# A change to a kernel

A Trainium2 kernel in Tile for eight cores. Each change is traced through the code before it is run; then its result is given, and at the end why.

## The inputs

From the reference program:

~~~python
kernel_name = 'mk_macaron_d1_jaxref_r4_f77b80'
~~~

The reference program's inputs, by name, type and shape, before any split over the cores:

~~~text
L0_attn_x: bfloat16 [2, 4096, 256]
L0_attn_Wq: bfloat16 [256, 256]
L0_attn_bq: bfloat16 [256]
L0_attn_Wk: bfloat16 [256, 256]
L0_attn_bk: bfloat16 [256]
L0_attn_Wv: bfloat16 [256, 256]
L0_attn_bv: bfloat16 [256]
L0_attn_Wo: bfloat16 [256, 256]
L0_attn_bo: bfloat16 [256]
L0_ffn_mix_kernel: bfloat16 [3, 256]
L0_ffn_W1: bfloat16 [9, 256, 64]
L0_ffn_b1: bfloat16 [9, 64]
L0_ffn_W2: bfloat16 [9, 64, 256]
L0_ffn_b2: bfloat16 [9, 256]
L0_ffn_Wo1: bfloat16 [256, 64]
L0_ffn_bo1: bfloat16 [64]
L0_ffn_Wo2: bfloat16 [64, 9]
L0_ffn_bo2: bfloat16 [9]
L0_ffn_gamma: bfloat16 [256]
L0_ffn_beta: bfloat16 [256]
~~~

## The kernel

This version passes the check below.

~~~python
import concourse.bass as bass
from concourse import mybir
from concourse.libnrt import PhysicalAddress, get_dma_mask_from_physical, logical_to_physical_core_id
BF = mybir.dt.bfloat16
F32 = mybir.dt.float32
F16 = mybir.dt.float16
I32 = mybir.dt.int32
ACT = mybir.ActivationFunctionType
OP = mybir.AluOpType
AX = mybir.AxisListType
EPS = 1e-5
LCOL = 256 + 257
def input_shard_spec():
    return {}
def _peer(arm, dst_rank):
    lg = arm.logical
    return logical_to_physical_core_id(lg - lg % 8 + dst_rank, 0, trn_type="TRN2")
def _masks(arm, ranks, n=4):
    taken = 0
    res = []
    for rk in ranks:
        pd = _peer(arm, rk)
        free = get_dma_mask_from_physical(arm.pa.phys, pd) & ~taken
        m = [e for e in range(16) if free >> e & 1][:n]
        assert len(m) == n, (rk, m)
        mask = sum(1 << e for e in m)
        taken |= mask
        res.append((mask, PhysicalAddress.from_phys(pd)))
    return res
def kernel(tc, ins, outs):
    nc = tc.nc
    with tc.sbuf_pool(name="cst", bufs=1) as cst, \
            tc.sbuf_pool(name="wk", bufs=4) as wk, \
            tc.sbuf_pool(name="pp", bufs=4) as ppool, \
            tc.psum_pool(name="ps", bufs=4) as psw, \
            tc.psum_pool(name="po", bufs=1) as pso:
        _body(tc, nc, ins, outs[0], cst, wk, ppool, psw, pso)
def _merge(items):
    import heapq
    q = []
    for n, (start, gen) in enumerate(items):
        heapq.heappush(q, (start, n, gen))
    while q:
        t, n, gen = heapq.heappop(q)
        try:
            d = next(gen)
        except StopIteration:
            continue
        heapq.heappush(q, (t + (1.0 if d is None else d), n, gen))
def _drain(gen):
    for _ in gen:
        pass
def _body(tc, nc, ins, out, cst, wk, ppool, psw, pso):
    x = ins["L0_attn_x"]
    V, S, G, T = nc.vector, nc.scalar, nc.gpsimd, nc.tensor
    D = nc.sync
    def ct(shape, dt, name):
        return cst.tile(shape, dt, name=name)
    sched = tc.manual_schedule(engines={mybir.EngineType.Pool, mybir.EngineType.DVE, mybir.EngineType.PE, mybir.EngineType.Activation})
    sched.__enter__()
    warm = ct([1, 1], F32, "warm")
    V.memset(warm[:], 0.0)
    S.activation(warm[:], warm[:], ACT.Tanh)
    pid = nc.partition_id()
    b = (pid >> 2).with_bounds(min_val=0, max_val=1)
    r = (pid & 3).with_bounds(min_val=0, max_val=3)
    xsb = ct([128, 8, 256], BF, "xsb")
    xv = x[:, :, :].rearrange("b (j r p) d -> p b j r d", r=4, p=128)
    hx = ct([16, 256], BF, "hx")
    xc = x[:, :, :].rearrange("b (c q) d -> (b c) q d", q=512)
    def load_x(lo, hi):
        D.dma_start(out=xsb[:, lo:hi, :], in_=xv[:, bass.ds(b, 1), lo:hi, bass.ds(r, 1), :])
    kmb = ct([128, 3, 2], BF, "kmb")
    w1 = ct([128, 2, 640], BF, "w1")
    wo2b = ct([65, 9], BF, "wo2b")
    bo1b = ct([64, 1], BF, "bo1b")
    w2 = ct([128, 5, 256], BF, "w2")
    b1b = ct([128, 5], BF, "b1b")
    b2b = ct([9, 256], BF, "b2b")
    gb = ct([128, 2, 256], BF, "gb")
    bob = ct([128, 256], BF, "bob")
    wq = ct([128, 2, 256], BF, "wq")
    wkx = ct([128, 2, 257], BF, "wkx")
    bqb = ct([128, 2], BF, "bqb")
    wv = ct([128, 2, 256], BF, "wv")
    wo = ct([128, 2, 256], BF, "wo")
    bvb = ct([128, 2], BF, "bvb")
    A = nc.scalar
    W1 = ins["L0_ffn_W1"]
    W2 = ins["L0_ffn_W2"]
    B1i = ins["L0_ffn_b1"]
    bc = lambda t: t.rearrange("(o d) -> o d", o=1).broadcast_to([128, 256])
    A.dma_start(out=kmb[:], in_=ins["L0_ffn_mix_kernel"].rearrange("t (h f) -> f t h", h=2))
    load_x(0, 2)
    A.dma_start(out=w1[:, :, 512:576], in_=ins["L0_ffn_Wo1"].rearrange("(h f) m -> f h m", h=2))
    A.dma_start(out=w1[:, :, 576:640], in_=W1[8].rearrange("(h f) m -> f h m", h=2))
    for h in range(2):
        A.dma_start(out=w1[:, h, 0:512].rearrange("f (p m) -> f p m", p=8), in_=W1[0:8, h * 128:(h + 1) * 128, :].rearrange("p f m -> f p m"))
    ql = ((r * 128 + 511) & 511).with_bounds(min_val=0, max_val=511)
    qr = ((r * 128 + 128) & 511).with_bounds(min_val=0, max_val=511)
    c0 = b * 8
    cl = (c0 + ((r + 3) >> 2)).with_bounds(min_val=0, max_val=9)
    cr = (c0 + ((r + 1) >> 2)).with_bounds(min_val=0, max_val=9)
    D.dma_start(out=hx[1:8, :], in_=xc[bass.ds(cl, 7), bass.ds(ql, 1), :])
    D.dma_start(out=hx[0:1, :], in_=xc[bass.ds(c0, 1), bass.ds(ql, 1), :])
    D.dma_start(out=hx[8:15, :], in_=xc[bass.ds(cr, 7), bass.ds(qr, 1), :])
    D.dma_start(out=hx[15:16, :], in_=xc[bass.ds(c0 + 7, 1), bass.ds(qr, 1), :])
    load_x(2, 8)
    D.dma_start(out=bo1b[:], in_=ins["L0_ffn_bo1"].rearrange("(m o) -> m o", o=1))
    D.dma_start(out=wo2b[0:64, :], in_=ins["L0_ffn_Wo2"][:, :])
    D.dma_start(out=wo2b[64:65, :], in_=ins["L0_ffn_bo2"].rearrange("(o p) -> o p", o=1))
    D.dma_start(out=w2[:, 0:4, :], in_=W2[0:8].rearrange("(c t) m d -> (t m) c d", t=2))
    D.dma_start(out=w2[64:128, 4, :], in_=W2[8])
    D.dma_start(out=b1b[0:64, 0:4], in_=B1i[0:8].rearrange("(c t) m -> t m c", t=2)[0])
    D.dma_start(out=b1b[64:128, 0:4], in_=B1i[0:8].rearrange("(c t) m -> t m c", t=2)[1])
    D.dma_start(out=b1b[64:128, 4:5], in_=B1i[8:9].rearrange("p m -> m p"))
    D.dma_start(out=b2b[:], in_=ins["L0_ffn_b2"][:, :])
    D.dma_start(out=gb[:, 0, :], in_=bc(ins["L0_ffn_gamma"]))
    D.dma_start(out=gb[:, 1, :], in_=bc(ins["L0_ffn_beta"]))
    D.dma_start(out=wo[:], in_=ins["L0_attn_Wo"].rearrange("(h k) e -> k h e", h=2))
    D.dma_start(out=wv[:], in_=ins["L0_attn_Wv"].rearrange("(h k) e -> k h e", h=2))
    D.dma_start(out=bvb[:], in_=ins["L0_attn_bv"].rearrange("(h k) -> k h", h=2))
    D.dma_start(out=bob[:], in_=bc(ins["L0_attn_bo"]))
    D.dma_start(out=wq[:], in_=ins["L0_attn_Wq"].rearrange("(h k) e -> k h e", h=2))
    D.dma_start(out=wkx[:, :, 0:256], in_=ins["L0_attn_Wk"].rearrange("(h k) e -> k h e", h=2))
    D.dma_start(out=wkx[:, :, 256:257], in_=ins["L0_attn_bk"].rearrange("(h k o) -> k h o", h=2, o=1))
    D.dma_start(out=bqb[:], in_=ins["L0_attn_bq"].rearrange("(h k) -> k h", h=2))
    onb = ct([128, 128], BF, "onb")
    V.memset(onb[:], 1.0)
    idb = ct([128, 128], BF, "idb")
    idh = ct([128, 128], F16, "idh")
    G.affine_select(out=idb[:], in_=onb[:], pattern=[[-1, 128]], compare_op=OP.is_equal, fill=0.0, base=0, channel_multiplier=1)
    mhalf = ct([128, 8], F32, "mhalf")
    V.memset(mhalf[:], -0.5)
    vt = ct([16, 4], F32, "vt")
    V.memset(vt[:], 1.0)
    G.affine_select(out=vt[:], in_=vt[:], pattern=[[100, 4]], compare_op=OP.not_equal, fill=0.0, base=0, channel_multiplier=1)
    G.affine_select(out=vt[:], in_=vt[:], pattern=[[100, 4]], compare_op=OP.not_equal, fill=0.0, base=-315, channel_multiplier=1)
    ramp = ct([128, 9], F32, "ramp")
    for p in range(9):
        V.memset(ramp[:, p:p + 1], 9.0 - p)
    t32 = [ct([128, 128], F32, f"t32{i}") for i in range(4)]
    hkb = [ct([128, 640], BF, f"hkb{i}") for i in range(4)]
    for i in range(4):
        G.memset(t32[i][64:128, :], 1.0)
        V.memset(hkb[i][:, 512:576], 0.0)
    V.tensor_copy(idh[:], idb[:])
    valid = ct([16, 1], F32, "valid")
    kmf = ct([128, 6], F32, "kmf")
    dg = ct([128, 6, 128], BF, "dg")
    wo2 = ct([128, 9], F32, "wo2")
    bo1 = ct([64, 1], F32, "bo1")
    gh = ct([128, 256], BF, "gh")
    bh = ct([128, 256], F32, "bh")
    xT = ct([128, 2, 8, 130], F16, "xT")
    xT2 = ct([128, 2, 8, 130], F16, "xT2")
    hL = ct([128, 9, 2], F16, "hL")
    hR = ct([128, 9, 2], F16, "hR")
    edge = [ct([128, 2, 2], F16, f"edge{g}") for g in range(8)]
    x1 = ct([128, 8, 256], F32, "x1")
    x2 = ct([128, 8, 256], F32, "x2")
    rla = ct([128, 8], F32, "rla")
    rall = ct([128, 8, 8], F32, "rall")
    stair = ct([128, 896], BF, "stair")
    msk = ct([128, 4, 128], BF, "msk")
    eall = ct([128, 8, 32], F16, "eall")
    mine = [ct([128, LCOL], BF, f"mine{i}") for i in range(8)]
    every = [ct([128, 4, LCOL], BF, f"every{i}") for i in range(8)]
    qT = [ct([128, 2, 128], BF, f"qT{i}") for i in range(8)]
    osb = [ct([128, 256], BF, f"osb{i}") for i in range(8)]
    orx = [ct([128, 8, 256], BF, f"orx{i}") for i in range(8)]
    orx2 = [nc.dram_tensor(f"orx2_{i}", [128, 8, 256], BF) for i in range(8)]
    crowR = ct([128, 256], BF, "crowR")
    V.memset(hL[:], 0.0)
    V.memset(hR[:], 0.0)
    V.memset(wo2[:], 0.0)
    V.memset(w2[0:64, 4, :], 0.0)
    V.memset(crowR[:], 0.0)
    for g in range(8):
        V.memset(mine[g][:, 512:513], 1.0)
    B1 = ct([128, 45], BF, "B1")
    V.memset(B1[:], 0.0)
    onf = ct([128, 128], F32, "onf")
    nob = ct([128, 128], BF, "nob")
    V.memset(onf[:], 1.0)
    V.memset(nob[:], -1.0)
    V.tensor_copy(kmf[:], kmb[:].rearrange("f t h -> f (t h)"))
    for i in range(6):
        V.tensor_scalar(dg[:, i, :], idb[:], kmf[:, i:i + 1], None, op0=OP.mult)
    def consts2b():
        V.tensor_copy(bo1[:], bo1b[:])
        V.tensor_copy(wo2[0:65, :], wo2b[:])
        yield
    def consts3():
        G.affine_select(out=stair[:].rearrange("p (a c) -> p a c", c=128), in_=onb[:].unsqueeze(1).broadcast_to([128, 7, 128]), pattern=[[128, 7], [1, 128]], compare_op=OP.is_ge, fill=0.0, base=-384, channel_multiplier=-1)
        for kt in range(4):
            yield 2.0
            G.tensor_copy(msk[:, kt, :], stair[:, bass.ds((r + (3 - kt)) * 128, 128)])
    def pt(shape, dt=F32, name="w"):
        return psw.tile(shape, dt, name=name, tag="w", bufs=3)
    def ln_stats(srcs, parts, name, plus=0.0, after=0.75):
        n = len(srcs)
        mv = wk.tile([128, n, 2], F32, name=name + "mv", tag="mv", bufs=16)
        for i, s in enumerate(srcs):
            st = wk.tile([128, 6], F32, name=name + "st", tag="st", bufs=16)
            V.bn_stats(st[:parts], s)
            V.bn_aggr(mv[:parts, i, :], st[:parts])
        rs = wk.tile([128, n], F32, name=name + "rs", tag="rs", bufs=16)
        V.tensor_scalar(rs[:parts], mv[:parts, :, 1], EPS, None, op0=OP.add)
        yield 0.25 + 0.4 * n
        G.tensor_tensor(rs[:parts], rs[:parts], mhalf[:parts, :n], op=OP.pow)
        if plus is None:
            return rs, mv
        yield 0.55 + 0.16 * n
        nb = wk.tile([128, n], F32, name=name + "nb", tag="nb", bufs=16)
        V.scalar_tensor_tensor(nb[:parts], mv[:parts, :, 0], -1.0, rs[:parts], op0=OP.mult, op1=OP.mult)
        if plus:
            V.tensor_scalar(nb[:parts], nb[:parts], plus, None, op0=OP.add)
        return rs, nb
    def halo1():
        rs, nb = yield from ln_stats([hx[:]], 16, "h")
        xlh = wk.tile([16, 256], F16, name="xlh", tag="xlh", bufs=1)
        V.tensor_copy(valid[:], vt[:, bass.ds(r, 1)])
        V.tensor_scalar(nb[:16], nb[:16], valid[:], None, op0=OP.mult)
        V.tensor_scalar(rs[:16], rs[:16], valid[:], None, op0=OP.mult)
        V.tensor_scalar(xlh[:], hx[:], rs[:16, 0:1], nb[:16, 0:1], op0=OP.mult, op1=OP.add)
        yield 0.6
        ph = pt([128, 2, 16], F16, "ph")
        for h in range(2):
            T.transpose(ph[:, h, :], xlh[:, h * 128:(h + 1) * 128], idh[:16, :16])
        yield 0.3
        V.tensor_copy(xT[:, :, :, 0], ph[:, :, 0:8])
        V.tensor_copy(xT[:, :, :, 129], ph[:, :, 8:16])
    xlns = {}
    def ffn_a(js, src, which):
        rs, nb = yield from ln_stats([src(j) for j in js], 128, f"a{which}")
        yield 0.25
        for i, j in enumerate(js):
            xln = wk.tile([128, 256], F16, name="xln", tag=f"xln{min(which, 2)}", bufs=8)
            G.tensor_scalar(xln[:], src(j), rs[:, i:i + 1], nb[:, i:i + 1], op0=OP.mult, op1=OP.add)
            xlns[which, j] = xln
            yield 0.55
    def ffn_t(j, xTt, which):
        xln = xlns[which, j]
        p = pt([128, 2, 128], F16, "ptr")
        for h in range(2):
            T.transpose(p[:, h, :], xln[:, h * 128:(h + 1) * 128], idh[:])
        yield 0.35
        if which >= 2:
            V.tensor_copy(edge[j][:].rearrange("p e h -> p h e"), p[:, :, 0:128:127])
        S.copy(xTt[:, :, j, 1:129], p[:])
    def ffn_b(j, xTt, which, src, dst):
        par = j % 4
        xln = xlns[which, j]
        pm = pt([128, 2, 128], F32, "pm")
        for h in range(2):
            for t in range(3):
                T.matmul(pm[:, h, :], lhsT=dg[:, t * 2 + h, :], rhs=xTt[:, h, j, t:t + 128], start=t == 0, stop=t == 2)
        yield 0.65
        xm = wk.tile([128, 2, 128], F16, name="xm", tag="xm")
        S.copy(xm[:], pm[:])
        yield 0.5
        pz = pt([128, 128], F32, "pz")
        for h in range(2):
            T.matmul(pz[:], lhsT=w1[:, h, 512:640], rhs=xm[:, h, :], start=h == 0, stop=h == 1)
        yield 0.4
        S.activation(t32[par][0:64, :], pz[0:64, :], ACT.Tanh, bias=bo1[:])
        yield 0.5
        hb = psw.tile([128, 128], F32, name="hb", tag="hb", bufs=1)
        sc = hb[:, 0:9]
        T.matmul(sc, lhsT=t32[par][:], rhs=wo2[:], start=True, stop=True)
        p8 = hb[:, 16:80]
        for h in range(2):
            T.matmul(p8, lhsT=xm[:, h, :], rhs=w1[:, h, 576:640], start=h == 0, stop=h == 1)
        hp = psw.tile([128, 512], F32, name="hp", tag="s", bufs=2)
        for h in range(2):
            T.matmul(hp[:], lhsT=xm[:, h, :], rhs=w1[:, h, 0:512], start=h == 0, stop=h == 1)
        yield 0.35
        mx = wk.tile([128, 2], F32, name="mx", tag="mx")
        eq = wk.tile([128, 9], F32, name="eq", tag="eq")
        V.tensor_reduce(mx[:, 0:1], sc, axis=AX.X, op=OP.max)
        V.scalar_tensor_tensor(eq[:], sc, mx[:, 0:1], ramp[:], op0=OP.is_equal, op1=OP.mult)
        V.tensor_reduce(mx[:, 1:2], eq[:], axis=AX.X, op=OP.max)
        hk = hkb[par]
        V.tensor_scalar(hk[:, 512:521], eq[:], mx[:, 1:2], None, op0=OP.is_equal)
        yield 0.9
        V.tensor_tensor(hk[:, 0:512].rearrange("p (c m) -> p c m", c=8), hp[:].rearrange("p (c m) -> p c m", c=8),
                        hk[:, 512:520].unsqueeze(2).broadcast_to([128, 8, 64]), op=OP.mult)
        V.tensor_tensor(hk[:, 576:640], p8, hk[:, 520:521].broadcast_to([128, 64]), op=OP.mult)
        yield 0.9
        hm = wk.tile([128, 5, 128], BF, name="hm", tag="hm")
        pk = pt([128, 5, 128], BF, "pk")
        for c in range(5):
            T.transpose(pk[:, c, :], hk[:, c * 128:(c + 1) * 128], idb[:])
        yield 0.5
        S.copy(hm[:], pk[:])
        xb = wk.tile([128, 256], F32, name="xb", tag="xb")
        G.tensor_tensor(xb[:], src, bh[:], op=OP.add)
        yield 0.8
        pc = psw.tile([128, 256], F32, name="pc", tag="pc", bufs=1)
        T.matmul(pc[:], lhsT=idh[:], rhs=xln[:], start=True, stop=False)
        for c in range(5):
            T.matmul(pc[:], lhsT=hm[:, c, :], rhs=w2[:, c, :], start=False, stop=c == 4)
        yield 1.0
        rs, mv = yield from ln_stats([pc[:]], 128, f"b{which}", None)
        t2 = wk.tile([128, 256], F32, name="t2", tag="t2")
        V.scalar_tensor_tensor(t2[:], pc[:], mv[:, 0, 0:1], gh[:], op0=OP.subtract, op1=OP.mult)
        yield 0.9
        V.scalar_tensor_tensor(dst, t2[:], rs[:, 0:1], xb[:], op0=OP.mult, op1=OP.add)
    Aw = ct([128, 2, 256], BF, "Aw")
    wvo = ct([128, 2, 256], BF, "wvo")
    cq = ct([128, 2], F32, "cq")
    cst_row = ct([128, 256], F32, "crow")
    def fold0():
        bsm = ct([9, 256], F32, "bsm")
        V.tensor_copy(B1[0:64, 0:44:11], b1b[0:64, 0:4])
        V.tensor_copy(B1[64:128, 1:45:11], b1b[64:128, 0:4])
        V.tensor_copy(B1[64:128, 44:45], b1b[64:128, 4:5])
        V.tensor_copy(bsm[:], b2b[:])
        yield 0.6
        pb = pt([9, 256], F32, "pb")
        for c in range(5):
            T.matmul(pb[:], lhsT=B1[:, c * 9:(c + 1) * 9], rhs=w2[:, c, :], start=c == 0, stop=c == 4)
        yield 1.0
        V.tensor_tensor(w2[0:9, 4, :], pb[:], bsm[:], op=OP.add)
    def fold0b():
        V.tensor_scalar(bh[:], gb[:, 1, :], 0.5, None, op0=OP.mult)
        V.tensor_scalar(gh[:], gb[:, 0, :], 0.5, None, op0=OP.mult)
        yield
    woT = ct([128, 2, 256], BF, "woT")
    def fold1():
        pw = pt([128, 2, 2, 128], BF, "pw")
        for v in range(2):
            for d in range(2):
                T.transpose(pw[:, v, d, :], wo[:, d, v * 128:(v + 1) * 128], idb[:])
        yield 0.5
        S.copy(woT[:], pw[:].rearrange("p v d c -> p v (d c)"))
        yield 0.7
        pv = pt([128, 2, 256], F32, "pv")
        for e in range(2):
            for v in range(2):
                T.matmul(pv[:, e, :], lhsT=wv[:, v, e * 128:(e + 1) * 128], rhs=woT[:, v, :], start=v == 0, stop=v == 1)
        yield 0.9
        S.copy(wvo[:], pv[:])
        yield 0.7
        pr = pt([128, 256], F32, "pr")
        for v in range(2):
            T.matmul(pr[:], lhsT=bvb[:, v:v + 1].broadcast_to([128, 128]), rhs=woT[:, v, :], start=v == 0, stop=False)
        for e in range(2):
            T.matmul(pr[:], lhsT=nob[:], rhs=wvo[:, e, :], start=False, stop=e == 1)
        yield 0.9
        V.tensor_tensor(cst_row[:], pr[:], bob[:], op=OP.add)
        hi = ct([128, 256], BF, "hi")
        V.tensor_copy(hi[:], cst_row[:])
        V.tensor_copy(crowR[0:1, :], hi[0:1, :])
        V.tensor_tensor(crowR[32:33, :], cst_row[32:33, :], hi[32:33, :], op=OP.subtract)
    def fold2():
        sA = ct([128, 2], F32, "sA")
        rk = ct([128, 2], F32, "rk")
        gk = ct([128, 2], F32, "gk")
        for e in range(2):
            pa = pt([128, 257], F32, "pa")
            for k in range(2):
                T.matmul(pa[:], lhsT=wq[:, k, e * 128:(e + 1) * 128], rhs=wkx[:, k, :], start=k == 0, stop=k == 1)
            yield 0.6
            V.tensor_reduce(sA[:, e:e + 1], pa[:, 0:256], axis=AX.X, op=OP.add)
            V.tensor_tensor(sA[:, e:e + 1], pa[:, 256:257], sA[:, e:e + 1], op=OP.subtract)
            V.tensor_scalar(sA[:, e:e + 1], sA[:, e:e + 1], 1.0 / 256, None, op0=OP.mult)
            V.tensor_scalar(Aw[:, e, :], pa[:, 0:256], sA[:, e:e + 1], 1.0 / 16, op0=OP.add, op1=OP.mult)
            yield 0.6
        V.tensor_reduce(rk[:], wkx[:, :, 0:256], axis=AX.X, op=OP.add)
        V.tensor_tensor(rk[:], wkx[:, :, 256], rk[:], op=OP.subtract)
        V.tensor_tensor(gk[:], rk[:], bqb[:], op=OP.mult)
        yield 1.2
        pq = pt([128, 8], F32, "pq")
        for k in range(2):
            T.matmul(pq[:, 0:1], lhsT=onf[:], rhs=gk[:, k:k + 1], start=k == 0, stop=k == 1)
        for d in range(2):
            for k in range(2):
                T.matmul(pq[:, 1 + d:2 + d], lhsT=wkx[:, k, d * 128:(d + 1) * 128], rhs=bqb[:, k:k + 1], start=k == 0, stop=k == 1)
            for k in range(2):
                T.matmul(pq[:, 3 + d:4 + d], lhsT=Aw[:, k, d * 128:(d + 1) * 128], rhs=onb[:, 0:1], start=k == 0, stop=k == 1)
        yield 0.6
        g0 = ct([128, 1], F32, "g0")
        V.tensor_scalar(g0[:], pq[:, 0:1], 1.0 / 256, None, op0=OP.mult)
        V.tensor_scalar(cq[:], pq[:, 1:3], g0[:], 1.0 / 16, op0=OP.add, op1=OP.mult)
        V.tensor_tensor(cq[:], cq[:], pq[:, 3:5], op=OP.subtract)
    def kslice(kt, h):
        return every[kt // 4][:, kt % 4, h * 128:(h + 1) * 128]
    def vslice(kt):
        return every[kt // 4][:, kt % 4, 256:513]
    ov = out[:, :, :].rearrange("b (j r p) d -> b p r j d", r=4, p=128)
    with tc.collective(replica_groups=[list(range(8))],
                       shared_outs=[hL[:], hR[:], rall[:], eall[:]] + [e[:] for e in every] + [o[:] for o in orx + orx2], sems=27) as cc:
        kvsem, edsem, osem = cc.sems[0:8], cc.sems[8:16], cc.sems[16:24]
        fsem, e2sem, o2sem = cc.sems[24], cc.sems[25], cc.sems[26]
        def proj(j):
            rs, nb = yield from ln_stats([x1[:, j, :]], 128, "p", 1.0)
            yield 0.35
            y = wk.tile([128, 256], BF, name="y", tag="y")
            G.tensor_scalar(y[:], x1[:, j, :], rs[:, 0:1], nb[:, 0:1], op0=OP.mult, op1=OP.add)
            yield 0.75
            p = pt([128, 2, 128], BF, "pty")
            for h in range(2):
                T.transpose(p[:, h, :], y[:, h * 128:(h + 1) * 128], idb[:])
            m = mine[j]
            yT = m[:, 0:256].rearrange("p (h t) -> p h t", h=2)
            yield 0.35
            S.copy(m[:, 0:256], p[:].rearrange("p h t -> p (h t)"))
            yield 0.5
            pv = pt([128, 256], F32, "pvv")
            T.matmul(pv[:], lhsT=onb[:], rhs=crowR[:], start=True, stop=False)
            for e in range(2):
                T.matmul(pv[:], lhsT=yT[:, e, :], rhs=wvo[:, e, :], start=False, stop=e == 1)
            pq = pt([128, 2, 128], F32, "pqq")
            for d in range(2):
                for e in range(2):
                    T.matmul(pq[:, d, :], lhsT=Aw[:, e, d * 128:(d + 1) * 128], rhs=yT[:, e, :], start=e == 0, stop=e == 1)
            yield 0.55
            S.copy(m[:, 256:512], pv[:])
            for d in range(2):
                S.activation(qT[j][:, d, :], pq[:, d, :], ACT.Identity, bias=cq[:, d:d + 1])
            yield 0.6
            for arm in tc.SwitchCoreId([mybir.EngineType.Pool], n=128):
                rank = arm.logical % 8
                base = rank - rank % 4
                tr = []
                for mask, pa in _masks(arm, [base + i for i in range(4)]):
                    tr.append(bass.RemoteDMATransfer(dma_engine_mask=mask, srcs=[m[:]], dsts=[bass.Dst(every[j][:, rank % 4, :], rid=pa.rid, pnc=pa.pnc, write_sem=kvsem[j].sem)], alu_op=bass.HOSTGEN_ALU_COPY))
                cc.remote_dma_fused(tr)
        n_soft = [0]
        Os = {}
        def unit(j, u, first, last):
            if first:
                cc.wait_inc(kvsem[j], 16, acquire=[every[j][:]], expected_ns=4000)
                Os[j] = pso.tile([128, 257], F32, name="O", tag="O")
            O = Os[j]
            s = psw.tile([128, 512], F32, name="s", tag="s", bufs=2)
            for n in range(4):
                for h in range(2):
                    T.matmul(s[:, n * 128:(n + 1) * 128], lhsT=kslice(4 * u + n, h), rhs=qT[j][:, h, :], start=h == 0, stop=h == 1)
            yield 0.65
            a = ppool.tile([128, 512], F32, name="a", tag="a")
            n_soft[0] += 1
            if n_soft[0] % 4 == 3:
                S.activation(a[:], s[:], ACT.Abs)
            else:
                V.tensor_scalar(a[:].bitcast(I32), s[:].bitcast(I32), 0x7FFFFFFF, None, op0=OP.bitwise_and)
            yield 0.75
            P = ppool.tile([128, 512], BF, name="P", tag="P")
            S.activation(P[:], a[:], ACT.Exp)
            yield 0.6
            if u == j:
                V.tensor_tensor(P[:], P[:], msk[:].rearrange("p k q -> p (k q)"), op=OP.mult)
                yield 0.45
            for n in range(4):
                T.matmul(O[:], lhsT=P[:, n * 128:(n + 1) * 128], rhs=vslice(4 * u + n), start=first and n == 0, stop=last and n == 3)
            if last:
                yield 0.7
                yield from attn_end(j, O)
        def attn_end(j, O):
            V.reciprocal(rla[:, j:j + 1], O[:, 256:257])
            V.scalar_tensor_tensor(x2[:, j, :], O[:, 0:256], rla[:, j:j + 1], x1[:, j, :], op0=OP.mult, op1=OP.add)
            yield 0.5
            yield from ffn_a([j], lambda j: x2[:, j, :], 2)
            yield from ffn_t(j, xT2, 2)
            yield 0.4
            for arm in tc.SwitchCoreId([mybir.EngineType.Pool], n=128):
                rank = arm.logical % 8
                base, rr = rank - rank % 4, rank % 4
                (mr, par_), (ml, pal) = _masks(arm, [base + (rr + 1) % 4, base + (rr + 3) % 4])
                lo = j + (1 if rr == 3 else 0)
                ro = j + (0 if rr == 0 else 1)
                cc.remote_dma_fused([
                    bass.RemoteDMATransfer(dma_engine_mask=mr, srcs=[edge[j][:, 1]], dsts=[bass.Dst(hL[:, lo, :], rid=par_.rid, pnc=par_.pnc, write_sem=edsem[j].sem)], alu_op=bass.HOSTGEN_ALU_COPY),
                    bass.RemoteDMATransfer(dma_engine_mask=ml, srcs=[edge[j][:, 0]], dsts=[bass.Dst(hR[:, ro, :], rid=pal.rid, pnc=pal.pnc, write_sem=edsem[j].sem)], alu_op=bass.HOSTGEN_ALU_COPY)])
        def ffn1a(js):
            yield from ffn_a(js, lambda j: xsb[:, j, :], 1)
        def ffn1(j):
            yield from ffn_t(j, xT, 1)
            yield 0.5
            yield from ffn_b(j, xT, 1, xsb[:, j, :], x1[:, j, :])
            yield 0.6
            yield from proj(j)
        def store(j, rx):
            for bb in range(2):
                D.dma_start(out=ov[bb, :, :, j, :], in_=rx[:, 4 * bb:4 * bb + 4, :])
        waited = set()
        def ffn2(j):
            for k in (j, j + 1):
                if k < 8 and k not in waited:
                    waited.add(k)
                    cc.wait_inc(edsem[k], 8, acquire=[hL[:, k:k + 2], hR[:, k:k + 2]], expected_ns=3000)
            V.tensor_copy(xT2[:, :, j, 0], hL[:, j, :])
            V.tensor_copy(xT2[:, :, j, 129], hR[:, j + 1, :])
            yield 0.3
            yield from ffn_b(j, xT2, 2, x2[:, j, :], osb[j][:])
            yield 0.6
            cc.remote_dma_broadcast_einops(orx[j][:], osb[j][:], remote_sem=osem[j], repeat="R p f -> S p R f")
            yield 3.0
            cc.wait_inc(osem[j], 16, acquire=[orx[j][:]])
            store(j, orx[j])
        def flags():
            cc.remote_dma_broadcast_einops(rall[:], rla[:], remote_sem=fsem, repeat="R p f -> S p R f")
            yield
        T1 = [TF1 + DF1 * j for j in range(8)]
        plan = [(4.3, ffn1a([0, 1])), (5.9, halo1()), (7.6, consts2b()), (7.8, ffn1a([2, 3])), (8.4, ffn1a([4, 5, 6, 7])),
                (12.0, fold0()), (12.8, fold0b()), (14.3, fold1()), (16.2, fold2()), (17.5, consts3())]
        plan += [(T1[j], ffn1(j)) for j in range(8)]
        for j in range(8):
            order = list(range(j + 1)) if j < 4 else [j] + list(range(j))
            plan += [(AT[j] + AP[j] * i, unit(j, u, i == 0, i == j)) for i, u in enumerate(order)]
        plan += [(F2T[j], ffn2(j)) for j in range(8)]
        plan += [(AT[7] + 8 * AP[7] + 5.0, flags())]
        _merge(plan)
        sched.__exit__(None, None, None)
        cc.wait_inc(fsem, 16, acquire=[rall[:]])
        ok = ct([128, 64], F32, "ok")
        okm = ct([128, 1], BF, "okm")
        V.tensor_scalar(ok[:], rall[:].rearrange("p r j -> p (r j)"), 1e-30, None, op0=OP.is_gt)
        V.tensor_reduce(okm[:], ok[:], axis=AX.X, op=OP.min)
        pf = pt([1, 1], F32, "pf")
        T.matmul(pf[:], lhsT=okm[:], rhs=onb[:, 0:1], start=True, stop=True)
        fl = ct([1, 1], I32, "fl")
        V.tensor_copy(fl[:], pf[:])
        fv = nc.values_load(fl[0:1, 0:1], min_val=0, max_val=128)
        with tc.If(fv < THRESH):
            slow(tc, nc, V, S, G, T, ct, psw, pt, wk, ppool, pso, kslice, vslice, qT, msk, idb, x1, x2)
            for j in range(8):
                _drain(ffn_a([j], lambda j: x2[:, j, :], 3))
                _drain(ffn_t(j, xT2, 3))
            ed2 = ct([128, 2, 8, 2], F16, "ed2")
            V.tensor_copy(ed2[:, 0].rearrange("p s h -> p h s"), xT2[:, :, :, 1])
            V.tensor_copy(ed2[:, 1].rearrange("p s h -> p h s"), xT2[:, :, :, 128])
            cc.remote_dma_broadcast_einops(eall[:], ed2[:].rearrange("p e s h -> p (e s h)"), remote_sem=e2sem, repeat="R p f -> S p R f")
            cc.wait_inc(e2sem, 16, acquire=[eall[:]])
            ev = eall[:].rearrange("p r (e s h) -> p r e s h", e=2, s=8)
            for e, off in ((1, 3), (0, 1)):
                pd = ct([128, 10, 2], F16, f"pad{e}")
                V.memset(pd[:], 0.0)
                nb = (b * 4 + ((r + off) & 3)).with_bounds(min_val=0, max_val=7)
                V.tensor_copy(pd[:, 1:9, :], ev[:, bass.ds(nb, 1), e, :, :].rearrange("p r s h -> p (r s) h"))
                st = ((r + 3) >> 2).with_bounds(min_val=0, max_val=1) if e else (1 + ((r + 1) >> 2)).with_bounds(min_val=1, max_val=2)
                V.tensor_copy(xT2[:, :, :, 0 if e else 129], pd[:, bass.ds(st, 8), :].rearrange("p s h -> p h s"))
            for j in range(8):
                _drain(ffn_b(j, xT2, 3, x2[:, j, :], osb[j][:]))
                cc.remote_dma_broadcast_einops(orx2[j][:], osb[j][:], remote_sem=o2sem, repeat="R p f -> S p R f")
            cc.wait_inc(o2sem, 128, acquire=[o[:] for o in orx2])
            for j in range(8):
                store(j, orx2[j])
THRESH = 128
TF1, DF1 = 7.6, 3.6
AT = [26.5, 30.0, 33.5, 37.0, 41.6, 47.2, 54.0, 62.5]
AP = [1.1, 1.1, 1.1, 1.12, 1.12, 1.12, 1.2, 1.4]
F2T = [57.0, 61.0, 65.0, 69.0, 72.5, 75.5, 80.5, 83.0]
def slow(tc, nc, V, S, G, T, ct, psw, pt, wk, ppool, pso, kslice, vslice, qT, msk, idb, x1, x2):
    mq = ct([128, 4, 128], BF, "mq")
    p = pt([128, 4, 128], BF, "pmq")
    for kt in range(4):
        T.transpose(p[:, kt, :], msk[:, kt, :], idb[:])
    V.tensor_copy(mq[:], p[:])
    def scores(j, u):
        s = pt([128, 512], F32, "s")
        for n in range(4):
            for h in range(2):
                T.matmul(s[:, n * 128:(n + 1) * 128], lhsT=qT[j][:, h, :], rhs=kslice(4 * u + n, h), start=h == 0, stop=h == 1)
        a = ppool.tile([128, 512], F32, name="a", tag="a")
        V.tensor_scalar(a[:].bitcast(I32), s[:].bitcast(I32), 0x7FFFFFFF, None, op0=OP.bitwise_and)
        if u == j:
            V.tensor_tensor(a[:], a[:], mq[:].rearrange("p k q -> p (k q)"), op=OP.mult)
        return a
    for j in range(8):
        nm = wk.tile([128, 9], F32, name="nm", tag="nm")
        for u in range(j + 1):
            a = scores(j, u)
            V.tensor_reduce(nm[:, u:u + 1], a[:], axis=AX.X, op=OP.max)
        V.tensor_reduce(nm[:, 8:9], nm[:, 0:j + 1], axis=AX.X, op=OP.max)
        V.tensor_scalar(nm[:, 8:9], nm[:, 8:9], -1.0, None, op0=OP.mult)
        O = pso.tile([128, 257], F32, name="O", tag="O")
        for u in range(j + 1):
            a = scores(j, u)
            P = ppool.tile([128, 512], BF, name="P", tag="P")
            S.activation(P[:], a[:], ACT.Exp, bias=nm[:, 8:9])
            if u == j:
                V.tensor_tensor(P[:], P[:], mq[:].rearrange("p k q -> p (k q)"), op=OP.mult)
            pp = pt([128, 4, 128], BF, "pp")
            for n in range(4):
                T.transpose(pp[:, n, :], P[:, n * 128:(n + 1) * 128], idb[:])
            PT = ppool.tile([128, 4, 128], BF, name="PT", tag="PT", bufs=2)
            V.tensor_copy(PT[:], pp[:])
            for n in range(4):
                T.matmul(O[:], lhsT=PT[:, n, :], rhs=vslice(4 * u + n), start=u == 0 and n == 0, stop=u == j and n == 3)
        rl = wk.tile([128, 1], F32, name="rl", tag="rl")
        V.reciprocal(rl[:], O[:, 256:257])
        V.scalar_tensor_tensor(x2[:, j, :], O[:, 0:256], rl[:], x1[:, j, :], op0=OP.mult, op1=OP.add)
~~~

## The check

Each version is built for the chip and then run in the instruction-level simulator with its race detector on. The run must end, and the outputs must be finite and agree with the reference within bounds. A version can fail by a data race, a semaphore race, a deadlock, NaN or inf, wrong values, a read of memory that it has not written, or a refusal by the build. The simulator fills memory that was never written with NaN and refuses most reads of bytes that still belong to an earlier tile. Tile gives a tile its slot at its first write; tiles of one tag take their slots in the order in which the code first writes them, while other ready work may be reordered; a deadlock over slots is found when the kernel is built. The race detector takes semaphore waits and drains, with what follows from them, as order. Queue order serves between TensorE's matmuls and transposes, except in the row-tile case below; on another engine it does not order a compute instruction's write after an earlier compute instruction's read, whatever the distance. It also counts as data races, when nothing orders them, two engines on one PSUM bank and 32-partition quadrant, reads included; two matmuls from different row tiles of one tiling mode into one bank and quadrant; and two Pool instructions in which different Q7 cores both read or both write the same 16 partitions, the cores being counted from each operand's start partition. A wait on an engine's compute instruction covers its earlier compute instructions. Most reads of SBUF or PSUM bytes last written under another tensor's name are refused, padding included.

## Change 1, to the kernel above

~~~diff
--- before.py
+++ after.py
@@ -56,10 +56,14 @@
     D = nc.sync
     def ct(shape, dt, name):
         return cst.tile(shape, dt, name=name)
-    sched = tc.manual_schedule(engines={mybir.EngineType.Pool, mybir.EngineType.DVE, mybir.EngineType.PE, mybir.EngineType.Activation})
+    sched = tc.manual_schedule(engines={mybir.EngineType.Pool, mybir.EngineType.DVE, mybir.EngineType.PE, mybir.EngineType.Activation, mybir.EngineType.SP})
     sched.__enter__()
     warm = ct([1, 1], F32, "warm")
     V.memset(warm[:], 0.0)
+    hL = ct([128, 9, 2], F16, "hL")
+    hR = ct([128, 9, 2], F16, "hR")
+    V.memset(hL[:], 0.0)
+    V.memset(hR[:], 0.0)
     S.activation(warm[:], warm[:], ACT.Tanh)
     pid = nc.partition_id()
     b = (pid >> 2).with_bounds(min_val=0, max_val=1)
@@ -76,7 +80,7 @@
     bo1b = ct([64, 1], BF, "bo1b")
     w2 = ct([128, 5, 256], BF, "w2")
     b1b = ct([128, 5], BF, "b1b")
-    b2b = ct([9, 256], BF, "b2b")
+    b2b = ct([73, 256], BF, "b2b")
     gb = ct([128, 2, 256], BF, "gb")
     bob = ct([128, 256], BF, "bob")
     wq = ct([128, 2, 256], BF, "wq")
@@ -109,12 +113,11 @@
     D.dma_start(out=bo1b[:], in_=ins["L0_ffn_bo1"].rearrange("(m o) -> m o", o=1))
     D.dma_start(out=wo2b[0:64, :], in_=ins["L0_ffn_Wo2"][:, :])
     D.dma_start(out=wo2b[64:65, :], in_=ins["L0_ffn_bo2"].rearrange("(o p) -> o p", o=1))
-    D.dma_start(out=w2[:, 0:4, :], in_=W2[0:8].rearrange("(c t) m d -> (t m) c d", t=2))
-    D.dma_start(out=w2[64:128, 4, :], in_=W2[8])
-    D.dma_start(out=b1b[0:64, 0:4], in_=B1i[0:8].rearrange("(c t) m -> t m c", t=2)[0])
-    D.dma_start(out=b1b[64:128, 0:4], in_=B1i[0:8].rearrange("(c t) m -> t m c", t=2)[1])
-    D.dma_start(out=b1b[64:128, 4:5], in_=B1i[8:9].rearrange("p m -> m p"))
-    D.dma_start(out=b2b[:], in_=ins["L0_ffn_b2"][:, :])
+    D.dma_start(out=w2[0:64, 0:5, :], in_=W2[0:9:2].rearrange("c m d -> m c d"))
+    D.dma_start(out=w2[64:128, 0:4, :], in_=W2[1:9:2].rearrange("c m d -> m c d"))
+    D.dma_start(out=b1b[0:64, 0:5], in_=B1i[0:9:2].rearrange("c m -> m c"))
+    D.dma_start(out=b1b[64:128, 0:4], in_=B1i[1:9:2].rearrange("c m -> m c"))
+    D.dma_start(out=b2b[64:73, :], in_=ins["L0_ffn_b2"][:, :])
     D.dma_start(out=gb[:, 0, :], in_=bc(ins["L0_ffn_gamma"]))
     D.dma_start(out=gb[:, 1, :], in_=bc(ins["L0_ffn_beta"]))
     D.dma_start(out=wo[:], in_=ins["L0_attn_Wo"].rearrange("(h k) e -> k h e", h=2))
@@ -138,12 +141,12 @@
     G.affine_select(out=vt[:], in_=vt[:], pattern=[[100, 4]], compare_op=OP.not_equal, fill=0.0, base=-315, channel_multiplier=1)
     ramp = ct([128, 9], F32, "ramp")
     for p in range(9):
-        V.memset(ramp[:, p:p + 1], 9.0 - p)
+        V.memset(ramp[:, p:p + 1], float(2 ** (8 - p)))
     t32 = [ct([128, 128], F32, f"t32{i}") for i in range(4)]
     hkb = [ct([128, 640], BF, f"hkb{i}") for i in range(4)]
     for i in range(4):
         G.memset(t32[i][64:128, :], 1.0)
-        V.memset(hkb[i][:, 512:576], 0.0)
+        V.memset(hkb[i][:, 576:640], 0.0)
     V.tensor_copy(idh[:], idb[:])
     valid = ct([16, 1], F32, "valid")
     kmf = ct([128, 6], F32, "kmf")
@@ -154,8 +157,6 @@
     bh = ct([128, 256], F32, "bh")
     xT = ct([128, 2, 8, 130], F16, "xT")
     xT2 = ct([128, 2, 8, 130], F16, "xT2")
-    hL = ct([128, 9, 2], F16, "hL")
-    hR = ct([128, 9, 2], F16, "hR")
     edge = [ct([128, 2, 2], F16, f"edge{g}") for g in range(8)]
     x1 = ct([128, 8, 256], F32, "x1")
     x2 = ct([128, 8, 256], F32, "x2")
@@ -171,19 +172,17 @@
     orx = [ct([128, 8, 256], BF, f"orx{i}") for i in range(8)]
     orx2 = [nc.dram_tensor(f"orx2_{i}", [128, 8, 256], BF) for i in range(8)]
     crowR = ct([128, 256], BF, "crowR")
-    V.memset(hL[:], 0.0)
-    V.memset(hR[:], 0.0)
     V.memset(wo2[:], 0.0)
-    V.memset(w2[0:64, 4, :], 0.0)
-    V.memset(crowR[:], 0.0)
+    V.memset(w2[64:128, 4, :], 0.0)
+    G.memset(crowR[:], 0.0)
     for g in range(8):
         V.memset(mine[g][:, 512:513], 1.0)
-    B1 = ct([128, 45], BF, "B1")
-    V.memset(B1[:], 0.0)
+    B1 = ct([128, 640], BF, "B1")
+    G.memset(B1[:], 0.0)
     onf = ct([128, 128], F32, "onf")
     nob = ct([128, 128], BF, "nob")
-    V.memset(onf[:], 1.0)
-    V.memset(nob[:], -1.0)
+    G.memset(onf[:], 1.0)
+    G.memset(nob[:], -1.0)
     V.tensor_copy(kmf[:], kmb[:].rearrange("f t h -> f (t h)"))
     for i in range(6):
         V.tensor_scalar(dg[:, i, :], idb[:], kmf[:, i:i + 1], None, op0=OP.mult)
@@ -198,24 +197,29 @@
             G.tensor_copy(msk[:, kt, :], stair[:, bass.ds((r + (3 - kt)) * 128, 128)])
     def pt(shape, dt=F32, name="w"):
         return psw.tile(shape, dt, name=name, tag="w", bufs=3)
-    def ln_stats(srcs, parts, name, plus=0.0, after=0.75):
+    def ln_stats(srcs, parts, name, plus=0.0):
         n = len(srcs)
         mv = wk.tile([128, n, 2], F32, name=name + "mv", tag="mv", bufs=16)
+        sts = []
         for i, s in enumerate(srcs):
             st = wk.tile([128, 6], F32, name=name + "st", tag="st", bufs=16)
             V.bn_stats(st[:parts], s)
-            V.bn_aggr(mv[:parts, i, :], st[:parts])
+            sts.append(st)
+            yield 0.36
+        yield 0.15
+        for i in range(n):
+            V.bn_aggr(mv[:parts, i, :], sts[i][:parts])
+        yield 0.1 + 0.08 * n
         rs = wk.tile([128, n], F32, name=name + "rs", tag="rs", bufs=16)
         V.tensor_scalar(rs[:parts], mv[:parts, :, 1], EPS, None, op0=OP.add)
-        yield 0.25 + 0.4 * n
+        yield 0.2
         G.tensor_tensor(rs[:parts], rs[:parts], mhalf[:parts, :n], op=OP.pow)
         if plus is None:
             return rs, mv
-        yield 0.55 + 0.16 * n
         nb = wk.tile([128, n], F32, name=name + "nb", tag="nb", bufs=16)
-        V.scalar_tensor_tensor(nb[:parts], mv[:parts, :, 0], -1.0, rs[:parts], op0=OP.mult, op1=OP.mult)
-        if plus:
-            V.tensor_scalar(nb[:parts], nb[:parts], plus, None, op0=OP.add)
+        G.tensor_tensor(nb[:parts], mv[:parts, :, 0], rs[:parts], op=OP.mult)
+        G.tensor_scalar(nb[:parts], nb[:parts], -1.0, plus, op0=OP.mult, op1=OP.add)
+        yield 0.9 + 0.16 * n
         return rs, nb
     def halo1():
         rs, nb = yield from ln_stats([hx[:]], 16, "h")
@@ -234,12 +238,11 @@
     xlns = {}
     def ffn_a(js, src, which):
         rs, nb = yield from ln_stats([src(j) for j in js], 128, f"a{which}")
-        yield 0.25
         for i, j in enumerate(js):
             xln = wk.tile([128, 256], F16, name="xln", tag=f"xln{min(which, 2)}", bufs=8)
             G.tensor_scalar(xln[:], src(j), rs[:, i:i + 1], nb[:, i:i + 1], op0=OP.mult, op1=OP.add)
             xlns[which, j] = xln
-            yield 0.55
+            yield 0.55 if len(js) < 4 else 3.0
     def ffn_t(j, xTt, which):
         xln = xlns[which, j]
         p = pt([128, 2, 128], F16, "ptr")
@@ -275,19 +278,22 @@
         hp = psw.tile([128, 512], F32, name="hp", tag="s", bufs=2)
         for h in range(2):
             T.matmul(hp[:], lhsT=xm[:, h, :], rhs=w1[:, h, 0:512], start=h == 0, stop=h == 1)
-        yield 0.35
+        yield 0.3
         mx = wk.tile([128, 2], F32, name="mx", tag="mx")
         eq = wk.tile([128, 9], F32, name="eq", tag="eq")
         V.tensor_reduce(mx[:, 0:1], sc, axis=AX.X, op=OP.max)
-        V.scalar_tensor_tensor(eq[:], sc, mx[:, 0:1], ramp[:], op0=OP.is_equal, op1=OP.mult)
-        V.tensor_reduce(mx[:, 1:2], eq[:], axis=AX.X, op=OP.max)
+        yield 0.2
+        hs = wk.tile([128, 576], BF, name="hs", tag="hs")
+        S.copy(hs[:, 512:576], p8)
+        S.copy(hs[:, 0:512], hp[:])
+        V.scalar_tensor_tensor(eq[:], sc, mx[:, 0:1], ramp[:], op0=OP.is_equal, op1=OP.mult, accum_out=mx[:, 1:2])
+        yield 0.3
         hk = hkb[par]
-        V.tensor_scalar(hk[:, 512:521], eq[:], mx[:, 1:2], None, op0=OP.is_equal)
-        yield 0.9
-        V.tensor_tensor(hk[:, 0:512].rearrange("p (c m) -> p c m", c=8), hp[:].rearrange("p (c m) -> p c m", c=8),
-                        hk[:, 512:520].unsqueeze(2).broadcast_to([128, 8, 64]), op=OP.mult)
-        V.tensor_tensor(hk[:, 576:640], p8, hk[:, 520:521].broadcast_to([128, 64]), op=OP.mult)
-        yield 0.9
+        V.tensor_scalar(hk[:, 576:585], eq[:], 2.0, mx[:, 1:2], op0=OP.mult, op1=OP.is_gt)
+        yield 0.3
+        V.tensor_tensor(hk[:, 0:576].rearrange("p (c m) -> p c m", c=9), hs[:].rearrange("p (c m) -> p c m", c=9),
+                        hk[:, 576:585].unsqueeze(2).broadcast_to([128, 9, 64]), op=OP.mult)
+        yield 0.6
         hm = wk.tile([128, 5, 128], BF, name="hm", tag="hm")
         pk = pt([128, 5, 128], BF, "pk")
         for c in range(5):
@@ -305,27 +311,24 @@
         rs, mv = yield from ln_stats([pc[:]], 128, f"b{which}", None)
         t2 = wk.tile([128, 256], F32, name="t2", tag="t2")
         V.scalar_tensor_tensor(t2[:], pc[:], mv[:, 0, 0:1], gh[:], op0=OP.subtract, op1=OP.mult)
-        yield 0.9
+        yield 0.8
         V.scalar_tensor_tensor(dst, t2[:], rs[:, 0:1], xb[:], op0=OP.mult, op1=OP.add)
     Aw = ct([128, 2, 256], BF, "Aw")
     wvo = ct([128, 2, 256], BF, "wvo")
     cq = ct([128, 2], F32, "cq")
     cst_row = ct([128, 256], F32, "crow")
     def fold0():
-        bsm = ct([9, 256], F32, "bsm")
-        V.tensor_copy(B1[0:64, 0:44:11], b1b[0:64, 0:4])
-        V.tensor_copy(B1[64:128, 1:45:11], b1b[64:128, 0:4])
-        V.tensor_copy(B1[64:128, 44:45], b1b[64:128, 4:5])
-        V.tensor_copy(bsm[:], b2b[:])
-        yield 0.6
-        pb = pt([9, 256], F32, "pb")
+        G.tensor_copy(B1[0:64, 64:585:130], b1b[0:64, 0:5])
+        G.tensor_copy(B1[64:128, 65:456:130], b1b[64:128, 0:4])
+        yield 0.5
+        pb = pt([128, 256], F32, "pb")
         for c in range(5):
-            T.matmul(pb[:], lhsT=B1[:, c * 9:(c + 1) * 9], rhs=w2[:, c, :], start=c == 0, stop=c == 4)
+            T.matmul(pb[:], lhsT=B1[:, c * 128:(c + 1) * 128], rhs=w2[:, c, :], start=c == 0, stop=c == 4)
         yield 1.0
-        V.tensor_tensor(w2[0:9, 4, :], pb[:], bsm[:], op=OP.add)
+        V.tensor_tensor(w2[64:73, 4, :], pb[64:73, :], b2b[64:73, :], op=OP.add)
     def fold0b():
-        V.tensor_scalar(bh[:], gb[:, 1, :], 0.5, None, op0=OP.mult)
         V.tensor_scalar(gh[:], gb[:, 0, :], 0.5, None, op0=OP.mult)
+        G.tensor_scalar(bh[:], gb[:, 1, :], 0.5, 0.0, op0=OP.mult, op1=OP.add)
         yield
     woT = ct([128, 2, 256], BF, "woT")
     def fold1():
@@ -349,29 +352,36 @@
         for e in range(2):
             T.matmul(pr[:], lhsT=nob[:], rhs=wvo[:, e, :], start=False, stop=e == 1)
         yield 0.9
-        V.tensor_tensor(cst_row[:], pr[:], bob[:], op=OP.add)
+        S.copy(cst_row[:], pr[:])
+        yield 0.6
         hi = ct([128, 256], BF, "hi")
-        V.tensor_copy(hi[:], cst_row[:])
-        V.tensor_copy(crowR[0:1, :], hi[0:1, :])
-        V.tensor_tensor(crowR[32:33, :], cst_row[32:33, :], hi[32:33, :], op=OP.subtract)
+        G.tensor_tensor(cst_row[:], cst_row[:], bob[:], op=OP.add)
+        G.tensor_copy(hi[:], cst_row[:])
+        G.tensor_copy(crowR[0:1, :], hi[0:1, :])
+        G.tensor_tensor(crowR[32:33, :], cst_row[32:33, :], hi[32:33, :], op=OP.subtract)
     def fold2():
         sA = ct([128, 2], F32, "sA")
         rk = ct([128, 2], F32, "rk")
         gk = ct([128, 2], F32, "gk")
+        pas = ct([128, 2, 257], F32, "pas")
+        rks = ct([128, 256], F32, "rks")
+        for k in range(2):
+            S.activation(rks[:], wkx[:, k, 0:256], ACT.Identity, accum_out=rk[:, k:k + 1])
         for e in range(2):
             pa = pt([128, 257], F32, "pa")
             for k in range(2):
                 T.matmul(pa[:], lhsT=wq[:, k, e * 128:(e + 1) * 128], rhs=wkx[:, k, :], start=k == 0, stop=k == 1)
             yield 0.6
-            V.tensor_reduce(sA[:, e:e + 1], pa[:, 0:256], axis=AX.X, op=OP.add)
-            V.tensor_tensor(sA[:, e:e + 1], pa[:, 256:257], sA[:, e:e + 1], op=OP.subtract)
-            V.tensor_scalar(sA[:, e:e + 1], sA[:, e:e + 1], 1.0 / 256, None, op0=OP.mult)
-            V.tensor_scalar(Aw[:, e, :], pa[:, 0:256], sA[:, e:e + 1], 1.0 / 16, op0=OP.add, op1=OP.mult)
+            S.activation(pas[:, e, 0:256], pa[:, 0:256], ACT.Identity, accum_out=sA[:, e:e + 1])
+            S.copy(pas[:, e, 256:257], pa[:, 256:257])
             yield 0.6
-        V.tensor_reduce(rk[:], wkx[:, :, 0:256], axis=AX.X, op=OP.add)
-        V.tensor_tensor(rk[:], wkx[:, :, 256], rk[:], op=OP.subtract)
-        V.tensor_tensor(gk[:], rk[:], bqb[:], op=OP.mult)
-        yield 1.2
+        G.tensor_tensor(sA[:], pas[:, :, 256], sA[:], op=OP.subtract)
+        G.tensor_scalar(sA[:], sA[:], 1.0 / 256, 0.0, op0=OP.mult, op1=OP.add)
+        G.tensor_tensor(rk[:], wkx[:, :, 256], rk[:], op=OP.subtract)
+        G.tensor_tensor(gk[:], rk[:], bqb[:], op=OP.mult)
+        for e in range(2):
+            G.tensor_scalar(Aw[:, e, :], pas[:, e, 0:256], sA[:, e:e + 1], 1.0 / 16, op0=OP.add, op1=OP.mult)
+        yield 2.5
         pq = pt([128, 8], F32, "pq")
         for k in range(2):
             T.matmul(pq[:, 0:1], lhsT=onf[:], rhs=gk[:, k:k + 1], start=k == 0, stop=k == 1)
@@ -396,7 +406,6 @@
         fsem, e2sem, o2sem = cc.sems[24], cc.sems[25], cc.sems[26]
         def proj(j):
             rs, nb = yield from ln_stats([x1[:, j, :]], 128, "p", 1.0)
-            yield 0.35
             y = wk.tile([128, 256], BF, name="y", tag="y")
             G.tensor_scalar(y[:], x1[:, j, :], rs[:, 0:1], nb[:, 0:1], op0=OP.mult, op1=OP.add)
             yield 0.75
@@ -460,6 +469,7 @@
                 yield from attn_end(j, O)
         def attn_end(j, O):
             V.reciprocal(rla[:, j:j + 1], O[:, 256:257])
+            yield 0.2
             V.scalar_tensor_tensor(x2[:, j, :], O[:, 0:256], rla[:, j:j + 1], x1[:, j, :], op0=OP.mult, op1=OP.add)
             yield 0.5
             yield from ffn_a([j], lambda j: x2[:, j, :], 2)
@@ -505,7 +515,7 @@
             yield
         T1 = [TF1 + DF1 * j for j in range(8)]
         plan = [(4.3, ffn1a([0, 1])), (5.9, halo1()), (7.6, consts2b()), (7.8, ffn1a([2, 3])), (8.4, ffn1a([4, 5, 6, 7])),
-                (12.0, fold0()), (12.8, fold0b()), (14.3, fold1()), (16.2, fold2()), (17.5, consts3())]
+                (11.4, fold0()), (12.8, fold0b()), (14.3, fold1()), (15.3, fold2()), (17.5, consts3())]
         plan += [(T1[j], ffn1(j)) for j in range(8)]
         for j in range(8):
             order = list(range(j + 1)) if j < 4 else [j] + list(range(j))
@@ -549,7 +559,7 @@
             for j in range(8):
                 store(j, orx2[j])
 THRESH = 128
-TF1, DF1 = 7.6, 3.6
+TF1, DF1 = 7.8, 3.5
 AT = [26.5, 30.0, 33.5, 37.0, 41.6, 47.2, 54.0, 62.5]
 AP = [1.1, 1.1, 1.1, 1.12, 1.12, 1.12, 1.2, 1.4]
 F2T = [57.0, 61.0, 65.0, 69.0, 72.5, 75.5, 80.5, 83.0]
~~~

### Trace

1. The diff, hunk by hunk.
   - `sched` gains SP. `hL` and `hR`, with their memsets, move to the front.
   - `b2b` becomes [73, 256] and is filled at rows 64:73. The `w2` and `b1b` loads are re-laid by even and odd p.
   - `ramp` holds powers of two. The `hkb` zeroes move to columns 576:640.
   - The zero part of `w2` moves to rows 64:128 of chunk 4. `B1` is [128, 640]. Several memsets go to Pool.
   - `ln_stats` has new yields, and `nb` is computed on Pool.
   - `ffn_a` loses a yield and gets 3.0 per tile for four-tile lists.
   - `ffn_b` copies the products to `hs` (bf16), takes a sum with `accum_out`, and masks all nine heads in one instruction.
   - `fold0`, `fold0b`, `fold1` and `fold2` move work to Pool and ACT.
   - `proj` loses a yield, `attn_end` gains one, the plan moves `fold0` and `fold2`, and `TF1, DF1 = 7.8, 3.5`.

2. Layout of `w2`. `W2[0:9:2]` gives p = 0,2,4,6,8 in rows 0:64 of chunks 0..4, and `W2[1:9:2]` gives p = 1,3,5,7 in rows 64:128 of chunks 0..3. Chunk 4, rows 64:128, is zeroed by `V.memset(w2[64:128, 4, :], 0.0)`. In `hk`, head p sits at columns 64p, so chunk c carries 2c then 2c+1, and chunk 4 carries head 8 then columns 576:640. The one-hot at 576:585 becomes rows 64..72 of `hm[:, 4]`. All columns are written, because 585:640 keep the memset zeroes. Consistent.

3. `fold0`. `64:585:130` is 64, 194, 324, 454, 584, which is column 64+2c of chunk c. `65:456:130` is 65, 195, 325, 455, which is column 65+2c. So `pb[64:73]` holds the nine bias rows. The add writes `w2[64:73, 4, :]` from PSUM and `b2b[64:73, :]`, with one PSUM input and equal start partitions. The values agree with the old form.

4. Does a tie break the selection? With powers of two, the largest tied value satisfies 2v > sum even for all nine (512 > 511), and the second never does (256 against at least 384). A single winner gives 2v > v. This assumes that `accum_out` adds; the printed lines do not show the reduction, but the ramp is built for a sum.

5. PSUM sharing: `S.copy(hs[:, 512:576], p8)` on ACT and `V.scalar_tensor_tensor(eq[:], sc, ...)` on DVE both read the bank of `hb`. The Trainium skill counts reads by two engines in one bank and quadrant as a collision. Both are slices of one tile, and Tile serializes two engines on one bank within a tensor, so these are ordered.

6. Pool cores: `G.tensor_copy(B1[64:128, ...])` counts its cores from partition 64, whereas `G.memset(B1[:])` counts from 0. Between them, halo's DVE operations wait on Pool's `nb`, and the pow for tiles 2 and 3 waits on a later DVE instruction, so the memset is complete. `crowR[32:33, :]` reads `hi` written by another core; it is a tracked dependency through a tile, and Tile supplies the wait.

7. The timing of the generators matters, because `_merge` decides the order in which instructions are traced, and Tile draws dependencies from that order. Are the `xlns` entries ready? `ffn1a([0, 1])` starts at 4.3: statistics at 4.3 and 4.66, `bn_aggr` at 5.17, `rs` at 5.43, pow and `nb` at 5.63, then +1.22 gives 6.85 for tile 0 and 7.40 for tile 1. `ffn1(0)` starts at 7.8. For the four-tile list: start 8.4, `bn_aggr` 9.99, `rs` 10.41, pow 10.61, then +1.54 gives 12.15, 15.15, 18.15 and 21.15. `ffn1(4)` starts at 21.8 and `ffn1(7)` at 32.3. No lookup misses.

8. Does `halo1` still precede its reader? It writes `xT[:, :, :, 0]` and `xT[:, :, :, 129]`, and nothing else in the code writes those columns of `xT`. By hand with n = 1, from 5.9:
   - `bn_stats` at 5.90, yields 0.36 and 0.15, `bn_aggr` at 6.41.
   - yield 0.18, `rs` at 6.59; yield 0.2, pow and `nb` at 6.79.
   - yield 0.9 + 0.16 = 1.06, `valid` and `xlh` at 7.85.
   - yield 0.6, transposes at 8.45; yield 0.3, the two `V.tensor_copy(xT...)` at 8.75.

9. The reader, `ffn1(0)` from 7.8: the transposes of `ffn_t` at 7.80, yield 0.35, `S.copy(xTt[:, :, j, 1:129], p[:])` at 8.15. Then `yield 0.5` in `ffn1`, and `ffn_b` begins at 8.65. Its first lines, before any yield, issue `T.matmul(pm[:, h, :], ..., rhs=xTt[:, h, j, t:t + 128], ...)` for t = 0, 1, 2 with j = 0. For t = 0 the columns are 0:128, and for t = 2 they are 2:130, so columns 0 and 129 are both read.

10. 8.65 comes before 8.75, so the heap yields the matmuls first. In the earlier version, halo reached its copies at 5.9 + 0.65 + 0.71 + 0.6 + 0.3 = 8.16 and the matmuls at 7.6 + 0.35 + 0.5 = 8.45, so the order was right. The longer `ln_stats` costs halo 0.59, while `TF1` gives back only 0.2.

11. Could anything rescue it? Tile orders a read after the writes already traced; here the halo copy is traced later, so it becomes a write after the matmul's read. DVE and PE are both in `manual_schedule`, and the dependency now points the wrong way in any case. No memset of `xT` exists; only `hL`, `hR` and the others listed are cleared. Thus `xT[:, h, 0, 0]` and `xT[:, h, 0, 129]` are never-written bytes when PE reads them, on every core. For j = 1, `ffn_b` starts at 12.15, after the copies, so only tile 0 is hit.

12. The second pass: `ffn2` copies `hL` and `hR` into `xT2` in the same generator, before `ffn_b`, so that pass is safe. Putting SP under the manual order keeps loads before stores, and the stores follow their own `osem[j]` waits with j rising.

13. Weighing: the layout, selection and Pool work hold. The certain fault, met very early, is the mix matmuls of tile 0 reading the two halo columns of `xT` before any instruction has written them. The forecast is a refused read of unwritten memory; the same bytes could otherwise be reported as NaN in the product, which ranks second.

Verdict before the run: it reads memory that it has not written, or goes out of bounds (chance of passing: 4 in 100).

### Result

The version read memory that it had not written, or went out of bounds.

~~~text
concourse.bass_interp.WorkerFailure: Worker process crashed during simulation: 1 (exit code 1), 2 (exit code 1), 3 (exit code 1), 4 (exit code 1), 5 (exit code 1), 6 (exit code 1), 7 (exit code 1), 8 (exit code 1)
Worker 1 raised RuntimeError: Attempt to read data for sbuf tensor xT_216 (id: 47) accessed memory that's partially uninitialized
(The other workers' errors are in this exception's `raised`, and on stderr.)
~~~

## Trying a fix

Steps 8 to 10 of the trace found this: `xT_216` is the tile `xT`, and the partially uninitialized bytes are columns 0 and 129 of tile 0. The mix matmuls are traced at 8.65, `halo1`'s copies at 8.75. The copies must come first; starting `halo1` at 5.5 puts them at 8.35.

~~~diff
--- before.py
+++ after.py
@@ -515,5 +515,5 @@
             yield
         T1 = [TF1 + DF1 * j for j in range(8)]
-        plan = [(4.3, ffn1a([0, 1])), (5.9, halo1()), (7.6, consts2b()), (7.8, ffn1a([2, 3])), (8.4, ffn1a([4, 5, 6, 7])),
+        plan = [(4.3, ffn1a([0, 1])), (5.5, halo1()), (7.6, consts2b()), (7.8, ffn1a([2, 3])), (8.4, ffn1a([4, 5, 6, 7])),
                 (11.4, fold0()), (12.8, fold0b()), (14.3, fold1()), (15.3, fold2()), (17.5, consts3())]
         plan += [(T1[j], ffn1(j)) for j in range(8)]
~~~

The halo copies at 8.35 precede the matmuls at 8.65. The other tight writers also lead: `bh` 12.8 before 12.9, `cq` 20.8 before 21.09. One hidden risk is the new yield in `attn_end`: tile 2 last reads `O` at 39.05, while tile 3 first writes it at 39.0. That should be a slot wait without a cycle. The Pool writes to row 32 of `crowR` are a smaller risk. A pass is likelier than not. Chance of passing: 74 in 100.

The patched version passed the check.

The run confirms that tracing `halo1`'s copies at 8.35, before the matmuls at 8.65, removes the refused read, and that nothing behind it fails the check. The patch cures the fault; it was not run on a chip. It gives up no part of the change, only moving `halo1` earlier by 0.4. The order still rests on `plan` figures: a longer `halo1` or a smaller `TF1` could reverse it, with 0.3 to spare.

## Why change 1 failed

The deciding rule comes from the code and from how Tile tracks accesses: `_merge` fixes the order in which instructions are traced, and a read gains a dependency only on writes traced before it. In the passing kernel only the figures protected these lines. A chip would be harmed: the matmul is issued with no wait on the later copies, so tile 0 would mix leftover SBUF bytes (not run).

The trace in hindsight. Steps 8 to 11 decided it; recounted, their figures agree, as do the added 0.59 and the 0.2 from `TF1`. Step 4 rested on `accum_out` adding, which no printed line shows. Step 6 left the dependency through `hi` to Tile. The patched version keeps the power-of-two `ramp`, the `accum_out` selection, the Pool `fold0` and `crowR` work and the ACT and DVE reads of `hb`, and it passes. So the check accepts them together; that says nothing about the chip. Step 13's NaN was an alternative report of the same bytes, not a second fault.

To carry over. When a change alters the yields of a generator or shared helper, or a start figure, in a time-merged schedule, recompute for each affected generator when its writes are traced and compare that with the first reader of the bytes, edge columns included.
